# A change to a kernel

A Trainium2 kernel in raw Bass. Each change is traced through the code before it is run; then its result is given, and at the end why.

## The inputs

The reference program's inputs, by name, type and shape:

~~~text
x: float32 [4, 128, 64, 160]
L0_conv_w1: float32 [128, 128]
L0_conv_b1: float32 [128]
L0_conv_g1: float32 [128]
L0_conv_be1: float32 [128]
L0_conv_m1: float32 [128]
L0_conv_v1: float32 [128]
L0_conv_off_w: float32 [27, 256, 3, 3]
L0_conv_off_b: float32 [27]
L0_conv_dcn_w: float32 [128, 128, 3, 3]
L0_conv_dcn_b: float32 [128]
L0_conv_g2: float32 [128]
L0_conv_be2: float32 [128]
L0_conv_m2: float32 [128]
L0_conv_v2: float32 [128]
L1_conv_kernel_td: float32 [128, 1, 9, 128]
L1_conv_kernel_dt: float32 [128, 1, 9, 128]
L1_conv_kernel_lr: float32 [128, 1, 9, 128]
L1_conv_kernel_rl: float32 [128, 1, 9, 128]
~~~

## The kernel

This version passes the check below. Parts that the changes do not touch are left out, as marked.

~~~python
from contextlib import ExitStack
import numpy as np
import concourse.bass as bass
from concourse import mybir
F32 = mybir.dt.float32
F32R = mybir.dt.float32r
I32 = mybir.dt.int32
U32 = mybir.dt.uint32
ALU = mybir.AluOpType
ACT = mybir.ActivationFunctionType
B, C, H, W = 4, 128, 64, 160
WP = W + 2
P = 128
PIX = H * WP
TILES = PIX // P
GROUPS = TILES // 3
GW = 3 * P
TAPS = 9
TG = 24
FLIP = TG * 512
FEAT = (H + 2) * WP + 2
FRONT = WP + 1
NTR = FRONT + FLIP
BACKS = (0, WP, 1, WP + 1)
N_EDGE = 40
CH = 27
BR = 4
BANDS = H // BR
SH, SW = H + 8, W + 8
XR = 8
FREE = 1
EPS = 1e-5
N_CONST = P + P + 2 * TILES + 2 * TAPS + 2 + 3 * CH
assert PIX % P == 0 and TILES % 3 == 0 and TILES % CH == 0
def shape_constants():
    c = np.zeros((P, N_CONST), np.float32)
    at = 0
    c[:, at:at + P] = np.eye(P, dtype=np.float32)
    at += P
    c[:, at:at + P] = np.kron(np.eye(32), np.full((4, 4), 0.25)).astype(np.float32)
    at += P
    pos = np.arange(TILES)[None, :] * P + np.arange(P)[:, None]
    c[:, at:at + 2 * TILES] = np.stack([pos // WP, pos % WP], -1).reshape(P, -1)
    at += 2 * TILES
    tap = np.arange(TAPS)
    c[:, at:at + 2 * TAPS] = np.stack([tap // 3 - 1, tap % 3 - 1], -1).reshape(-1)
    at += 2 * TAPS
    c[:, at:at + 2] = [H, W]
    at += 2
    for kx in range(3):
        for o in range(CH):
            c[32 * kx + o, at + CH * kx + o] = 1.0
    return c
def build(nc, x, consts, params, w1t, offw, offb, dcnw, sweepw, out):
    tables = [nc.dram_tensor(f"table{n}", (rows, 4 * C), F32, kind="Internal").ap()
              for n, rows in enumerate((NTR, NTR, 2 * NTR))]
    table_of = [(tables[0], 0), (tables[1], 0), (tables[2], 0), (tables[2], NTR)]
    x_pos = nc.dram_tensor("x_pos", (P, B * PIX), F32, kind="Internal").ap()
    feat_pos = nc.dram_tensor("feat_pos", (P, B * PIX), F32, kind="Internal").ap()
    mid_pos = nc.dram_tensor("mid_pos", (P, B * PIX), F32, kind="Internal").ap()
    wts_d = nc.dram_tensor("wts_d", (P, B * TILES * TAPS * 4), F32, kind="Internal").ap()
    idx_d = nc.dram_tensor("idx_d", (P, B * TILES * TAPS), U32, kind="Internal").ap()
    mid_img = mid_pos.rearrange("p (b h w) -> p b h w", b=B, w=WP)
    with ExitStack() as ctx:
        def sb(name, shape, dt=F32):
            return ctx.enter_context(nc.sbuf_tensor(name, shape, dt))
        def sem(name):
            return ctx.enter_context(nc.semaphore(name))
        cst = sb("cst", [P, N_CONST])
        prm = sb("prm", [P, 10])
        w1_sb = sb("w1_sb", [P, C])
        offw_sb = sb("offw_sb", [P, 6, 96])
        offb_sb = sb("offb_sb", [P, CH])
        dcn_sb = sb("dcn_sb", [P, TAPS, C])
        bn = sb("bn", [P, 8])
        at = 0
        ident = cst[:, at:at + P]
        at += P
        avg4 = cst[:, at:at + P]
        at += P
        yx_of = cst[:, at:at + 2 * TILES].rearrange("p (t v) -> p t v", v=2)
        at += 2 * TILES
        tap_yx = cst[:, at:at + 2 * TAPS]
        at += 2 * TAPS
        last_yx = cst[:, at:at + 2]
        at += 2
        select = cst[0:96, at:at + 3 * CH].rearrange("p (a o) -> p a o", a=3)
        inv1, inv2, c1, c2 = (bn[:, k:k + 1] for k in (2, 3, 4, 5))
        stat = sb("stat", [P, 2 * BANDS, 6])
        mv = sb("mv", [P, 2])
        dev = sb("dev", [P, 4])
        norm = sb("norm", [P, 2, 2])
        SHARED = CH * 149 + GW + 2 + 2048
        arena = sb("arena", [P, FLIP + FEAT + SHARED])
        def carve(start):
            at = [start]
            def part(n):
                a = arena[:, at[0]:at[0] + n]
                at[0] += n
                assert at[0] <= FLIP + FEAT + SHARED
                return a
            return part
        part = carve(0)
# ... lines 104 to 107 left out
        part = carve(FLIP + FEAT)
        ysb = part(GW + 2)
        off = part(CH * 27).rearrange("p (t o) -> p t o", o=27)
        pyx = part(CH * 18)
        fl_f = part(CH * 18)
        gt = part(CH * 18)
        mask = part(CH * 9)
        wa, wb = gt[:, 0:CH * 9], gt[:, CH * 9:CH * 18]
        wout = part(CH * 36)
        ridx = part(CH * 9)
        stage = part(2 * 512).rearrange("p (s n) -> p s n", s=2)
        tband = part(2 * 512).rearrange("p (s t c) -> p s t c", s=2, c=C)
        part = carve(0)
        state = part(2 * SH * SW).rearrange("p (b h w) -> p b h w", b=2, w=SW)
        wstage = part(TAPS * C)
        xres_flat = part(2 * XR * W)
        xres = xres_flat.rearrange("p (s r w) -> p s r w", s=2, w=W)
# ... lines 125 to 132 left out
        corners = sb("corners", [P, 3, TAPS, 4 * C])
        wts = sb("wts", [P, 3, TAPS, 4])
# ... lines 135 to 139 left out
        def bank(name, shape):
            return ctx.enter_context(nc.psum_tensor(name, shape, F32))
        pt = [bank(f"pt{u}", [P, 512]) for u in range(3)]
        pacc = bank("pacc", [P, 512])
        pa = bank("pa", [P, 512])
        pb = bank("pb", [P, 512])
        pl = bank("pl", [P, 512])
        pc = bank("pc", [P, 512])
        const_in = sem("const_in")
# ... lines 149 to 171 left out
        y_ready = sem("y_ready")
        sel_mm = sem("sel_mm")
        off_done = sem("off_done")
# ... lines 175 to 185 left out
        blended = sem("blended")
# ... lines 187 to 209 left out
        V_STEPS, H_STEPS = H - 1, W - 1
        NXR = H // XR
        LAST = B * GROUPS
        def before(g, j):
            return (g, j - 1) if j else (g - 1, 2)
        def program(e, loop):
            def alone(parts):
                for _, part in parts:
                    part()
            def group(g, items=([], [], []), first=False, hooks=((), (), ())):
                for j in range(3):
                    e.tile(g, j, first and j == 0, first, hooks[j], items[j])
            def later(parts):
                return [(at + 4.5, part) for at, part in parts]
# ... lines 224 to 242 left out
            def groups(g0, n, items):
                cuts = [0, *(g - g0 for g in (GROUPS, 2 * GROUPS) if g0 < g < g0 + n), n]
                for start, stop in zip(cuts, cuts[1:]):
                    if g0 + start == GROUPS:
                        e.gate(1, 2)
                    with loop(start, stop) as i:
                        group(i + g0, items(i))
            def three_offsets(b, c, i):
                return [e.offsets(b, c, 3 * i + q) for q in range(3)]
            def finish_first():
                for g in range(3):
                    group(g, three_offsets(0, 1, g), first=(g == 0))
                e.weights(0, 1)
                with loop(0, 3) as i:
                    group(i + 3, three_offsets(0, 2, i))
                e.save_weights(0, 1)
                e.weights(0, 2)
# ... lines 260 to 272 left out
                    def offsets_and_rows(i):
                        parts = three_offsets(b, c, i)
                        if c < 2:
                            parts[0] = parts[0] + e.table_rows(b, i + 3 * c)
                        else:
                            for j in range(2):
                                parts[j] = parts[j] + e.table_rows(b, 2 * i + (6 + j))
                        return parts
# ... lines 281 to 284 left out
            def row_hooks(p, sweep, t0, n, tiles):
                sub = [(lambda q=q: e.row_step(p, sweep, t0 + q, (q + V_STEPS * sweep) % 2),
                        lambda q=q: e.row_rest(p, sweep, t0 + q, (q + V_STEPS * sweep) % 2)) for q in range(n)]
                return [sub[n * t // tiles:n * (t + 1) // tiles] for t in range(tiles)]
            def col_hooks(p, sweep, t0, n):
                sub = [(lambda q=q: e.col_step(p, sweep, t0 + q, (q + H_STEPS * sweep) % 2), lambda: None)
                       for q in range(n)]
                return [sub[n * t // 3:n * (t + 1) // 3] for t in range(3)]
# ... lines 293 to 357 left out
        def hook_spots(n):
            return [4] if n == 1 else [9 * (i + 1) // n - 1 for i in range(n)]
        class Idle:
            def nothing(self, *a):
                pass
            def no_parts(self, *a):
                return []
# ... lines 365 to 368 left out
        def row_count(p, sweep, t):
            return t + (2 * p + sweep) * V_STEPS
        def col_count(p, sweep, t):
            return t + (2 * p + sweep - 2) * H_STEPS
        def row_at(sweep, t):
            return bass.ds(t + 5, 1) if sweep == 0 else bass.ds(t * -1 + (4 + H - 2), 1)
        def col_at(sweep, t):
            return bass.ds(t + 5, 1) if sweep == 2 else bass.ds(t * -1 + (4 + W - 2), 1)
        block = ctx.enter_context(nc.Block())
        @block.sync
        def _(sp):
            class Loads(Idle):
                def start(self):
                    for count in (feat_done, y_ready, off_done, sel_mm):
                        sp.sem_inc(count, FREE)
                    sp.sem_inc(tband_ready, 2)
                    for count in (*raw_saved, *tband_saved, *out_saved, *mid_saved):
                        sp.sem_inc(count, 16 * FREE)
                    sp.dma_start(cst[:], consts).then_inc(const_in, 16)
                    sp.dma_start(prm[:], params).then_inc(const_in, 16)
                    sp.dma_start(w1_sb[:], w1t).then_inc(const_in, 16)
                    sp.dma_start(offw_sb[:], offw).then_inc(const_in, 16)
                    sp.dma_start(offb_sb[:], offb.partition_broadcast(P)).then_inc(const_in, 16)
                    sp.dma_start(dcn_sb[:], dcnw).then_inc(const_in, 16)
                    sp.wait_ge(zeroed, 1)
                    for corner, back in enumerate(BACKS):
                        for lo, hi in ((0, FRONT - back), (NTR - back, NTR)):
                            for r in range(lo, hi, P):
                                n = min(P, hi - r)
                                for rows, row0 in table_of:
                                    sp.dma_start(rows[row0 + r:row0 + r + n, corner * C:(corner + 1) * C],
                                                 tband[0:n, 0, 0]).then_inc(edge_saved, 16)
                def gate(self, b, c):
                    sp.wait_ge(wout_saved, 16 * (3 * b + c + 1))
                    sp.wait_ge(iout_saved, 16 * (3 * b + c + 1))
                    sp.wait_ge(feat_saved, 16 * (b + 1))
                    for s in range(4):
                        sp.wait_ge(raw_saved[s], 64 * (b + 1) + 16 * FREE)
                def store_mid(self, g, j):
                    sp.wait_ge(mid_ready, 3 * g + (j + 1))
                    sp.dma_start(mid_pos[:, bass.ds(g * GW + j * P, P)], mid[:, j, :]).then_inc(mid_saved[j], 16)
                def tile(self, g, j, first, first_group, hooks, items):
                    if not first_group:
                        sp.wait_ge(blended, 81 * g + 27 * (j - 2))
                    sp.dma_start(wts[:, j], wts_d[:, bass.ds(g * 108 + j * 36, 36)].rearrange("p (k c) -> p k c", c=4)).then_inc(wts_in[j], 16)
                    if not first_group:
                        sp.wait_ge(fetched[j], 144 * g)
                    sp.dma_start(idx[:, j], idx_d[:, bass.ds(g * 27 + j * 9, 9)]).then_inc(idx_in[j], 16)
                    if not first_group:
                        self.store_mid(g - 1, j)
                    sp.dma_start(res[:, j, 0, :], feat_pos[:, bass.ds(g * GW + j * P, P)]).then_inc(res_in[j], 16)
                    sp.dma_start(res[:, j, 1, :], x_pos[:, bass.ds(g * GW + j * P, P)]).then_inc(res_in[j], 16)
                def last_tile(self):
                    for j in range(3):
                        self.store_mid(LAST - 1, j)
                def sweep_weights(self, p, sweep):
                    sp.wait_ge(pads_zero, 1)
                    if sweep < 2:
                        sp.wait_ge(wstage_split, 2 * (2 * p + sweep))
                    if sweep == 0 and p:
                        sp.wait_ge(col_mm, H_STEPS * 2 * p)
                    if sweep == 2:
# ... lines 431 to 438 left out
                def sweep_end(self, p, im):
                    sp.wait_ge(col_mm, 2 * H_STEPS * (p + 1))
                    with sp.Fori(0, NXR // 2) as i:
                        for s in range(2):
                            sp.wait_ge(out_saved[s], 16 * i + 16 * ((NXR // 2) * (2 * p + im) + FREE))
                            sp.dma_start(xres[:, s], mid_img[:, 2 * p + im, bass.ds((2 * i + s) * XR, XR), 0:W]).then_inc(xres_in[s], 16)
                def end(self):
                    for s in range(2):
                        sp.wait_ge(out_saved[s], 16 * ((NXR // 2) * B + FREE))
            program(Loads(), sp.Fori)
        @block.gpsimd
        def _(pool):
            class Gathers(Idle):
                def start(self):
                    pool.memset(flip, 0.0).then_inc(flip_zero, 1)
                def gate(self, b, c):
                    self.table = table_of[b][0]
                    if b == 0:
                        pool.wait_ge(edge_saved, 16 * N_EDGE)
                    for s in range(2):
                        pool.wait_ge(tband_saved[s], 64 * (TG // 2) * (b + 1 if b < 2 else B) + 16 * FREE)
                def tile(self, g, j, first, first_group, hooks, items):
                    pool.wait_ge(idx_in[j], 16 * g + 16)
                    if not first_group:
                        pool.wait_ge(pt_mm, 9 * g + (3 * j - 6))
                    pool.sem_inc(fetch_begun, 1)
                    for k in range(TAPS):
                        pool.indirect_dma_start(
                            out=corners[:, j, k, :], out_offset=None, in_=self.table,
                            in_offset=bass.IndirectOffsetOnAxis(ap=idx[:, j, k:k + 1], axis=0)).then_inc(fetched[j], 16)
            program(Gathers(), pool.Fori)
        @block.tensor
        def _(pe):
            def group_average(n):
                for k in range(2):
                    pe.wait_ge(stat_step, 5 * n + 1 + 2 * k)
                    src = mv[:, 0:1] if k == 0 else dev[:, 1:2]
                    pe.matmul(pa[:, k:k + 1], avg4, src, start=True, stop=True).then_inc(avg_mm, 1)
            def turn(g, j, u, first):
                pe.wait_ge(blended, 81 * g + (27 * j + 9 * (u + 1)))
                if not first:
                    pe.wait_ge(samp_ready, 9 * g + (3 * j + u - 2))
                for k in range(3):
                    mm = pe.transpose(pt[u][:, k * P:(k + 1) * P], corners[:, j, 3 * u + k, 0:C], ident)
                mm.then_inc(pt_mm, 1)
            def product(g, j, u):
                pe.wait_ge(samp_ready, 9 * g + (3 * j + u + 1))
                if u == 0:
                    pe.wait_ge(pre_ready, 3 * g + j)
                for k in range(3):
                    mm = pe.matmul(pacc[:, 0:P], dcn_sb[:, 3 * u + k, :], samp[:, u, k, :],
                                   start=(u == 0 and k == 0), stop=(u == 2 and k == 2))
                mm.then_inc(acc_mm, 1)
            class Products(Idle):
                def start(self):
                    pe.wait_ge(const_in, 96)
                def image_norm(self, b):
                    pe.wait_ge(off_done, GROUPS * b + FREE)
                    group_average(b)
                    pe.wait_ge(stat_step, 5 * b + 4)
                    pe.wait_ge(norm_ready, b + 1)
                def band(self, b, i, q):
                    def products(s):
                        n = 4 * i + (BANDS * b + 2 * q + s)
                        pe.wait_ge(f_ready, n + 1)
                        pe.wait_ge(feat_done, n + FREE)
                        for h, ps in enumerate((pa, pb)):
                            mm = pe.matmul(ps[:, 0:2 * W], w1_sb[:], fband[:, s, 2 * h:2 * h + 2, :], start=True, stop=True)
                        mm.then_inc(feat_mm, 1)
                    return [(1.8, lambda: products(0)), (3.2, lambda: products(1))]
                def save_feat(self, b):
                    pe.wait_ge(feat_done, BANDS * (b + 1) + FREE)
                def table_rows(self, b, m):
                    def turn_rows(s, ps):
                        pe.wait_ge(staged, 2 * m + (TG * b + s + 1))
                        pe.wait_ge(tband_ready, 2 * m + (TG * b + s + 1))
                        for t in range(4):
                            mm = pe.transpose(ps[:, t * P:(t + 1) * P], stage[:, s, t * P:(t + 1) * P], ident)
                        mm.then_inc(turned, 1)
                    return [(1.2, lambda: turn_rows(0, pl)), (2.2, lambda: turn_rows(1, pc))]
                def offsets(self, b, c, i):
                    n = i + (GROUPS * b + 9 * c)
                    def convolve():
                        pe.wait_ge(y_ready, n + FREE)
                        for k in range(6):
                            src = (flip, feat)[k // 3]
                            mm = pe.matmul(pa[0:96, 0:GW + 2], offw_sb[:, k, :], src[:, bass.ds(i * GW + (9 * c * GW + (k % 3) * WP), GW + 2)],
                                           start=(k == 0), stop=(k == 5))
                        mm.then_inc(conv_mm, 1)
                    def add_taps():
                        pe.wait_ge(y_ready, n + (1 + FREE))
                        pe.wait_ge(off_done, n + FREE)
                        for t in range(3):
                            for kx in range(3):
                                mm = pe.matmul(pb[:, t * CH:(t + 1) * CH], ysb[0:96, t * P + kx:t * P + kx + P], select[:, kx, :],
                                               start=(kx == 0), stop=(kx == 2))
                        mm.then_inc(sel_mm, 1)
                    return [(-0.4, convolve), (3.4, add_taps)]
                def tile(self, g, j, first, first_group, hooks, items):
                    lag = [] if first else [
                        (-0.5, lambda: turn(*before(g, j), 2, first_group and j == 1)),
                        (0.5, lambda: product(*before(g, j), 1)),
                        (1.5, lambda: product(*before(g, j), 2))]
                    own = [(2.9, lambda: turn(g, j, 0, first)), (5.9, lambda: turn(g, j, 1, first)),
                           (6.5, lambda: product(g, j, 0))]
                    spots = hook_spots(len(hooks))
                    ahead = [(spots[i - 1] + 0.1 if i else -1.0,
                              lambda i=i: hooks[i][0]()) for i in range(len(hooks))]
                    for _, piece in sorted(lag + own + ahead + items, key=lambda at: at[0]):
                        piece()
                def last_tile(self):
                    turn(LAST - 1, 2, 2, False)
                    product(LAST - 1, 2, 1)
                    product(LAST - 1, 2, 2)
                def state_norm(self, p, im):
                    pe.wait_ge(off_done, GROUPS * B + FREE)
                    pe.wait_ge(tband_ready, TG * B + 2)
                    group_average(B + 2 * p + im)
                def sweep_weights(self, p, sweep):
                    if sweep < 2:
                        pe.wait_ge(wstage_split, 2 * (2 * p + sweep + 1))
                    elif sweep == 2:
                        pe.wait_ge(wstage_in, 16 * (3 * p + 3))
                    else:
                        pe.wait_ge(wleft_in, 16 * (p + 1))
                def row_step(self, p, sweep, t, par):
                    n = row_count(p, sweep, t)
                    pe.wait_ge(row_hi_ready, n + (p + 1))
                    for part in range(3):
                        if part == 2:
                            pe.wait_ge(row_lo_ready, n + (p + 1))
                        for k in range(TAPS):
                            mm = pe.matmul((pl, pc)[par][:, 0:2 * W], (sw_lo if part == 1 else sw_hi)[:, k, :],
                                           (row_lo if part == 2 else row_hi)[:, :, k:k + W],
                                           start=(part == 0 and k == 0), stop=(part == 2 and k == TAPS - 1))
                    mm.then_inc(row_mm, 1)
                def col_step(self, p, sweep, t, par):
                    n = col_count(p, sweep, t)
                    pe.wait_ge(col_ready, n + (p + 1))
                    for k in range(TAPS):
                        mm = pe.matmul(pl[:, 0:2 * H], wcol[sweep - 2].rearrange("p (k o) -> p k o", o=C)[:, k, :], col[:, par, :, k:k + H],
                                       start=(k == 0), stop=(k == TAPS - 1))
                    mm.then_inc(col_mm, 1)
            program(Products(), pe.Fori)
        @block.scalar
        def _(act):
            def root(n):
                act.wait_ge(stat_step, 5 * n + 4)
                act.activation(dev[:, 3:4], dev[:, 2:3], ACT.Sqrt).then_inc(std_done, 1)
            def scale_corner(g, j, u):
                if u == 0:
                    act.wait_ge(wts_in[j], 16 * g + 16)
                    act.wait_ge(fetched[j], 144 * g + 144)
                for k in range(3 * u, 3 * u + 3):
                    op = act.activation(corners[:, j, k, 0:C], corners[:, j, k, 0:C], ACT.Copy, scale=wts[:, j, k, 0:1])
                op.then_inc(scaled, 1)
            def keep_samples(g, j, u, first):
                act.wait_ge(pt_mm, 9 * g + (3 * j + u + 1))
                if not first:
                    act.wait_ge(acc_mm, 9 * g + (3 * j + u - 2))
                act.copy(samp[:, u].rearrange("p k n -> p (k n)"), pt[u][:, 0:3 * P]).then_inc(samp_ready, 1)
            def normalize(g, j):
                act.wait_ge(acc_mm, 9 * g + (3 * j + 3))
                if not (isinstance(g, int) and g == 0):
                    act.wait_ge(mid_ready, 3 * g + (j - 2))
                act.activation(pre[:, j], pacc[:, 0:P], ACT.Identity, bias=c2, scale=inv2).then_inc(pre_ready, 1)
            class Activations(Idle):
                def start(self):
                    act.wait_ge(bn_step, 1)
                    act.activation(bn[:, 6:8], bn[:, 0:2], ACT.Sqrt).then_inc(bn_step, 1)
                    act.wait_ge(bn_step, 5)
                def begin(self, b):
                    act.wait_ge(zeroed, 1)
                    if b:
                        act.wait_ge(wout_saved, 48 * b)
                        act.wait_ge(calc, 14 * 3 * b)
                def load(self, b, at, q, second):
                    if second:
                        for s in range(2):
                            act.wait_ge(raw_saved[2 * q + s], 16 * at + 16 * (4 * b + FREE))
                    else:
                        act.wait_ge(raw_used, 4 * at + (16 * b + 2 * q + 1))
                    for s in range(2):
                        rows = bass.ds(at * 16 + (8 * q + 4 * s), BR)
                        act.dma_start(raw[:, 2 * q + s, :, 0:W], x[b, :, rows, :]).then_inc(raw_in[2 * q + s], 16)
                def statistics(self, b, i, q):
                    def loads():
                        if q == 0:
                            self.load(b, 2 * i, 0, False)
                        if q < 3:
                            self.load(b, 2 * i + (q + 1) // 2, (q + 1) % 2, False)
                    return [(-2, loads)]
                def image_norm(self, b):
                    root(b)
                    act.wait_ge(norm_ready, b + 1)
                    act.wait_ge(feat_saved, 16 * b)
                    act.wait_ge(conv_mm, GROUPS * b)
                    act.wait_ge(raw_used, 16 * (b + 1) + 3)
                    if b == 0:
                        act.wait_ge(flip_zero, 2)
                        act.wait_ge(edge_saved, 16 * N_EDGE)
                def band_load(self, b, i):
                    def loads():
                        self.load(b, i, 0, True)
                        self.load(b, i, 1, True)
                    return [(-2, loads)]
                def band(self, b, i, q):
                    def normalize_bands():
                        for s in range(2):
# ... lines 648 to 651 left out
                            act.activation(fband[:, s], raw[:, slot, :, 0:W], ACT.Identity, bias=norm[:, 0, 1:2],
                                           scale=norm[:, 0, 0:1]).then_inc(f_ready, 1)
                        for s in range(2):
                            slot = 2 * q + s
                            act.wait_ge(f_ready, 4 * i + (BANDS * b + 2 * q + s + 1))
                            act.dma_start(x_pos[:, bass.ds(i * 16 * WP + (b * PIX + (8 * q + 4 * s) * WP), BR * WP)],
                                          raw[:, slot].rearrange("p r w -> p (r w)")).then_inc(raw_saved[slot], 16)
                    def keep_feat(s):
                        act.wait_ge(feat_mm, 4 * i + (BANDS * b + 2 * q + s + 1))
                        for h, ps in enumerate((pa, pb)):
                            rows = feat[:, bass.ds((i * 16 + (8 * q + 4 * s + 2 * h + 1)) * WP, 2 * WP)].rearrange("p (r w) -> p r w", w=WP)
                            op = act.activation(rows[:, :, 1:1 + W], ps[:, 0:2 * W].rearrange("p (r w) -> p r w", w=W),
                                                ACT.Identity, bias=c1, scale=inv1)
                        op.then_inc(feat_done, 1)
                    return [(0.5, normalize_bands), (2.6, lambda: keep_feat(0)), (4.0, lambda: keep_feat(1))]
                def save_feat(self, b):
                    act.wait_ge(feat_done, BANDS * (b + 1) + FREE)
                    act.dma_start(feat_pos[:, b * PIX:(b + 1) * PIX], feat[:, WP + 1:WP + 1 + PIX]).then_inc(feat_saved, 16)
                    for s in range(2):
                        act.wait_ge(tband_saved[s], 64 * (TG // 2) * b + 16 * FREE)
                def table_rows(self, b, m):
                    def keep_rows(s, ps):
                        act.wait_ge(turned, 2 * m + (TG * b + s + 3))
                        act.wait_ge(tband_saved[s], 64 * m + (64 * (TG // 2) * b + 16 * FREE))
                        act.copy(tband[:, s].rearrange("p t c -> p (t c)"), ps[:, 0:512]).then_inc(tband_ready, 1)
                    def store_rows(s):
                        act.wait_ge(tband_ready, 2 * m + (TG * b + s + 3))
                        for corner, back in enumerate(BACKS):
                            table, row0 = table_of[b]
                            rows = table[bass.ds(m * 1024 + (row0 + FRONT - back + 512 * s), 512), corner * C:(corner + 1) * C]
                            act.dma_start(rows.rearrange("(t p) c -> p t c", p=P), tband[:, s]).then_inc(tband_saved[s], 16)
                    return [(1.6, lambda: keep_rows(0, pl)), (2.7, lambda: keep_rows(1, pc)),
                            (2.8, lambda: store_rows(0)), (3.6, lambda: store_rows(1))]
                def offsets(self, b, c, i):
                    n = i + (GROUPS * b + 9 * c)
                    def keep_taps():
                        act.wait_ge(conv_mm, n + 1)
                        act.wait_ge(sel_mm, n + FREE)
                        act.copy(ysb[0:96, :], pa[0:96, 0:GW + 2]).then_inc(y_ready, 1)
                    return [(2.2, keep_taps)]
                def offsets_begin(self, b):
                    for s in range(4):
                        act.wait_ge(raw_saved[s], 64 * (b + 1) + 16 * FREE)
                def weights(self, b, c):
                    act.wait_ge(off_done, GROUPS * b + 9 * (c + 1) + FREE)
                    act.wait_ge(calc, 14 * (3 * b + c))
                    act.activation(mask.rearrange("p (t k) -> p t k", k=9), off[:, :, 18:27], ACT.Sigmoid).then_inc(mask_ready, 1)
                def save_weights(self, b, c):
                    act.wait_ge(wout_ready, 2 * (3 * b + c + 1))
                    t0 = b * TILES + c * CH
                    act.dma_start(wts_d[:, t0 * 36:(t0 + CH) * 36], wout).then_inc(wout_saved, 16)
                    act.dma_start(idx_d[:, t0 * 9:(t0 + CH) * 9], iout[:]).then_inc(iout_saved, 16)
                def tile(self, g, j, first, first_group, hooks, items):
                    pieces = [(-1, lambda: scale_corner(g, j, 0)), (0.3, lambda: scale_corner(g, j, 1)),
                              (0.4, lambda: scale_corner(g, j, 2)), (3.5, lambda: keep_samples(g, j, 0, first)),
                              (6.4, lambda: keep_samples(g, j, 1, first))]
                    if not first:
                        pieces += [(-0.2, lambda: keep_samples(*before(g, j), 2, first_group and j == 1)),
                                   (2.5, lambda: normalize(*before(g, j)))]
                    spots = hook_spots(len(hooks))
                    pieces += [(spots[i] + 0.1, hooks[i][0]) for i in range(len(hooks))] + items
                    for _, piece in sorted(pieces, key=lambda at: at[0]):
                        piece()
                def last_tile(self):
                    keep_samples(LAST - 1, 2, 2, False)
                    normalize(LAST - 1, 2)
                def state_load(self, p, im):
                    act.wait_ge(pads_zero, 1)
                    if p:
                        act.wait_ge(out_ready, NXR * (im + 1))
                    for j in range(3):
                        act.wait_ge(mid_saved[j], 16 * (GROUPS * (2 * p + im + 1) + FREE))
                    act.dma_start(state[:, im, 4:4 + H, 4:4 + W], mid_img[:, 2 * p + im, :, 0:W]).then_inc(state_in[im], 16)
                def state_norm(self, p, im):
                    root(B + 2 * p + im)
                def normalize_state(self, p, im, k):
                    if im == 0:
                        act.wait_ge(norm_ready, B + 2 * p + 1)
                        rows = state[:, im, 4 + k * H // 4:4 + (k + 1) * H // 4, 4:4 + W]
                        act.activation(rows, rows, ACT.Identity, bias=norm[:, im, 1:2], scale=norm[:, im, 0:1]).then_inc(state_norm, 1)
                def col_step(self, p, sweep, t, par):
                    n = col_count(p, sweep, t)
                    act.wait_ge(col_ready, n + (p + 2))
                    act.copy(state[:, :, 4:4 + H, col_at(sweep, t)].rearrange("p b h w -> p b (h w)"),
                             col[:, 1 - par, :, 4:4 + H]).then_inc(col_kept, 1)
                def sweep_end(self, p, im):
                    with act.Fori(0, NXR // 2) as i:
                        for s in range(2):
                            act.wait_ge(out_ready, 2 * i + (NXR * (2 * p + im) + s + 1))
                            act.dma_start(out[2 * p + im, :, bass.ds((2 * i + s) * XR, XR), :], xres[:, s]).then_inc(out_saved[s], 16)
            program(Activations(), act.Fori)
        @block.vector
        def _(dve):
            def group_norm(n, im):
# ... lines 746 to 748 left out
                dve.wait_ge(avg_mm, 2 * n + 1)
                dve.tensor_tensor(dev[:, 0:1], mv[:, 0:1], pa[:, 0:1], ALU.subtract).then_inc(stat_step, 1)
                dve.wait_ge(stat_step, s0 + 2)
                dve.scalar_tensor_tensor(out=dev[:, 1:2], in0=dev[:, 0:1], scalar=dev[:, 0:1], in1=mv[:, 1:2],
                                         op0=ALU.mult, op1=ALU.add).then_inc(stat_step, 1)
                dve.wait_ge(avg_mm, 2 * n + 2)
                dve.tensor_scalar(dev[:, 2:3], pa[:, 1:2], EPS, None, ALU.add).then_inc(stat_step, 1)
                dve.wait_ge(std_done, n + 1)
                dve.reciprocal(norm[:, im, 0:1], dev[:, 3:4]).then_inc(stat_step, 1)
# ... lines 758 to 760 left out
            def rows_and_weights(b, c):
                done = [14 * (3 * b + c)]
                def link(op):
                    done[0] += 1
                    op.then_inc(calc, 1)
                    dve.wait_ge(calc, done[0])
                t3 = lambda a: a.rearrange("p (t k) -> p t k", t=CH)
                yx = pyx.rearrange("p (m v) -> p m v", v=2)
                link(dve.tensor_tensor(pyx.rearrange("p (t k v) -> p t k v", t=CH, v=2),
                                       off[:, :, 0:18].rearrange("p t (k v) -> p t k v", v=2),
                                       yx_of[:, c * CH:(c + 1) * CH, :].unsqueeze(2).to_broadcast([P, CH, TAPS, 2]), ALU.add))
                link(dve.tensor_tensor(t3(pyx), t3(pyx), tap_yx.unsqueeze(1).to_broadcast([P, CH, 18]), ALU.add))
                link(dve.scalar_tensor_tensor(out=yx, in0=yx, scalar=-1.0,
                                              in1=last_yx.unsqueeze(1).to_broadcast([P, CH * TAPS, 2]),
                                              op0=ALU.max, op1=ALU.min))
                link(dve.tensor_copy(fl_i[:], pyx))
# ... lines 777 to 781 left out
                link(dve.scalar_tensor_tensor(out=ridx, in0=fl[:, :, 0], scalar=float(WP), in1=fl[:, :, 1],
                                              op0=ALU.mult, op1=ALU.add))
                n = 3 * b + c
                dve.wait_ge(iout_saved, 16 * n)
                dve.tensor_scalar(iout[:], ridx, float(table_of[b][1] + FRONT + WP + 1), None, ALU.add).then_inc(wout_ready, 1)
                dve.wait_ge(mask_ready, n + 1)
                dve.wait_ge(wout_saved, 16 * n)
# ... lines 789 to 791 left out
                link(dve.tensor_tensor(wq[:, :, 3], yx[:, :, 0], wa, ALU.mult))
                dve.tensor_tensor(wq[:, :, 2], wa, wq[:, :, 3], ALU.subtract)
                link(dve.tensor_tensor(wq[:, :, 1], yx[:, :, 0], wb, ALU.mult))
                dve.tensor_tensor(wq[:, :, 0], wb, wq[:, :, 1], ALU.subtract).then_inc(wout_ready, 1)
                dve.wait_ge(wout_ready, 2 * (n + 1))
                dve.sem_inc(calc, 1)
            def finish_tile(g, j):
                dve.wait_ge(pre_ready, 3 * g + (j + 1))
                dve.wait_ge(res_in[j], 32 * g + 32)
                dve.tensor_tensor(pre[:, j], pre[:, j], res[:, j, 0], ALU.add).then_inc(pre_sum, 1)
                dve.wait_ge(pre_sum, 3 * g + (j + 1))
                dve.wait_ge(mid_saved[j], 16 * g + 16 * FREE)
                dve.scalar_tensor_tensor(out=mid[:, j], in0=pre[:, j], scalar=0.0, in1=res[:, j, 1],
                                         op0=ALU.max, op1=ALU.add).then_inc(mid_ready, 1)
            def blend(g, j, u, c):
                for k in range(3):
                    if c > 1:
                        dve.wait_ge(blended, 81 * g + (27 * j + 9 * u + 3 * (c - 2) + k + 1))
                    tap = corners[:, j, 3 * u + k, :]
                    dve.scalar_tensor_tensor(out=tap[:, 0:C], in0=tap[:, c * C:(c + 1) * C],
                                             scalar=wts[:, j, 3 * u + k, c:c + 1], in1=tap[:, 0:C],
                                             op0=ALU.mult, op1=ALU.add).then_inc(blended, 1)
            class Vectors(Idle):
                def start(self):
                    dve.memset(arena[:, FLIP + FEAT:FLIP + FEAT + SHARED], 0.0).then_inc(zeroed, 1)
                    dve.sem_inc(raw_used, 3)
                    dve.sem_inc(flipped, 2)
                    dve.sem_inc(turned, 2)
                    dve.wait_ge(const_in, 96)
                    pr = prm[:].rearrange("p (l v) -> p l v", v=5)
                    dve.tensor_scalar(bn[:, 0:2], pr[:, :, 4], EPS, None, ALU.add).then_inc(bn_step, 1)
                    dve.wait_ge(bn_step, 2)
                    dve.reciprocal(bn[:, 0:2], bn[:, 6:8]).then_inc(bn_step, 1)
# ... lines 825 to 828 left out
                    for l in range(2):
                        op = dve.scalar_tensor_tensor(out=bn[:, 4 + l:5 + l], in0=bn[:, 6 + l:7 + l], scalar=bn[:, 2 + l:3 + l],
                                                      in1=pr[:, l, 2:3], op0=ALU.mult, op1=ALU.add)
                    op.then_inc(bn_step, 1)
                    dve.memset(feat, 0.0).then_inc(flip_zero, 1)
# ... lines 834 to 836 left out
                def statistics(self, b, i, q):
                    def band_stats(s):
                        dve.wait_ge(raw_in[2 * (q % 2) + s], 32 * i + 16 * (8 * b + q // 2 + 1))
                        for h in range(2):
                            op = dve.bn_stats(stat[:, bass.ds(16 * i + (4 * q + 2 * s + h), 1), :].rearrange("p a s -> p (a s)"),
                                              raw[:, 2 * (q % 2) + s, 2 * h:2 * h + 2, 0:W])
                        op.then_inc(raw_used, 1)
                    return [(3.5, lambda: band_stats(0)), (4.5, lambda: band_stats(1))]
                def image_norm(self, b):
                    dve.wait_ge(raw_used, 16 * (b + 1) + 3)
                    group_norm(b, 0)
                    dve.wait_ge(conv_mm, GROUPS * b)
                    dve.wait_ge(wout_saved, 48 * b)
                    if b == 0:
                        dve.wait_ge(flip_zero, 2)
                def band(self, b, i, q):
                    def flip_band(s):
                        dve.wait_ge(f_ready, 4 * i + (BANDS * b + 2 * q + s + 1))
                        rows = flip[:, bass.ds((i * 16 + (8 * q + 4 * s + 1)) * WP, BR * WP)].rearrange("p (r w) -> p r w", w=WP)
                        dve.tensor_copy(rows[:, :, 1:1 + W], fband[:, s, :, ::-1]).then_inc(flipped, 1)
                    return [(1.5, lambda: flip_band(0)), (3.5, lambda: flip_band(1))]
                def save_feat(self, b):
                    dve.wait_ge(flipped, 2 + BANDS * (b + 1))
                def table_rows(self, b, m):
                    def stage_rows(s):
                        dve.wait_ge(turned, 2 * m + (TG * b + s + 1))
                        dve.tensor_copy(stage[:, s, :], flip[:, bass.ds(m * 1024 + s * 512, 512)]).then_inc(staged, 1)
                    return [(0.1, lambda: stage_rows(0)), (1.1, lambda: stage_rows(1))]
                def offsets(self, b, c, i):
                    def add_bias():
                        dve.wait_ge(sel_mm, i + (GROUPS * b + 9 * c + 1 + FREE))
                        dve.tensor_tensor(off[:, bass.ds(3 * i, 3), :], pb[:, 0:3 * CH].rearrange("p (t o) -> p t o", t=3),
                                          offb_sb[:].unsqueeze(1).to_broadcast([P, 3, CH]), ALU.add).then_inc(off_done, 1)
                    return [(9, add_bias)]
                def offsets_begin(self, b):
                    for s in range(4):
                        dve.wait_ge(raw_saved[s], 64 * (b + 1) + 16 * FREE)
                    dve.wait_ge(feat_mm, BANDS * (b + 1))
                def weights(self, b, c):
                    dve.wait_ge(off_done, GROUPS * b + 9 * (c + 1) + FREE)
                    rows_and_weights(b, c)
                def tile(self, g, j, first, first_group, hooks, items):
                    spots = hook_spots(len(hooks))
                    for phase in range(9):
                        u, c = phase // 3, phase % 3 + 1
                        for i, spot in enumerate(spots):
                            if spot == phase:
                                hooks[i][0]()
                        if c == 1:
                            dve.wait_ge(scaled, 9 * g + (3 * j + u + 1))
                        blend(g, j, u, c)
                        for i, spot in enumerate(spots):
                            if spot == phase:
                                hooks[i][1]()
                        for at, part in items:
                            if phase <= at < phase + 1:
                                part()
                    if not first:
                        finish_tile(*before(g, j))
                    for at, part in items:
                        if at >= 9:
                            part()
                def last_tile(self):
                    finish_tile(LAST - 1, 2)
# ... lines 901 to 913 left out
                def state_stats(self, p, im, k):
                    def two_rows(m):
                        dve.wait_ge(state_in[im], 16 * (p + 1))
                        dve.bn_stats(stat[:, m, :], state[:, im, 2 * m + 4:2 * m + 6, 4:4 + W]).then_inc(state_stats, 1)
                    return [(0.5 + 0.75 * (m - k * 11), lambda m=m: two_rows(m)) for m in range(k * 11, min(k * 11 + 11, H // 2))]
                def state_norm(self, p, im):
                    dve.wait_ge(state_stats, (H // 2) * (2 * p + im + 1))
                    group_norm(B + 2 * p + im, im)
                def normalize_state(self, p, im, k):
                    if im == 1:
                        dve.wait_ge(norm_ready, B + 2 * p + 2)
                        rows = state[:, im, 4 + k * H // 4:4 + (k + 1) * H // 4, 4:4 + W]
                        dve.tensor_scalar(rows, rows, norm[:, 1, 0:1], norm[:, 1, 1:2], ALU.mult, ALU.add).then_inc(state_norm, 1)
                def first_row(self, p):
                    n = 2 * V_STEPS * p
                    dve.wait_ge(state_norm, 8 * (p + 1))
                    if p:
                        dve.wait_ge(row_mm, n)
                    row = state[:, :, 4, 4:4 + W]
                    dve.tensor_scalar(row_hi[:, :, 4:4 + W], row, 1.0, None, ALU.mult).then_inc(row_hi_ready, 1)
                    self.leave(row, n + (p + 1))
                def leave(self, row, n):
                    dve.wait_ge(row_hi_ready, n)
                    dve.tensor_tensor(row_lo[:, :, 4:4 + W], row, row_hi[:, :, 4:4 + W].bitcast(F32),
                                      ALU.subtract).then_inc(row_lo_ready, 1)
                def sweep_weights(self, p, sweep):
# ... lines 940 to 945 left out
                    taps = wstage.rearrange("p (k o) -> p k o", o=C)
                    dve.tensor_copy(sw_hi[:], taps).then_inc(wstage_split, 1)
                    dve.wait_ge(wstage_split, 2 * w + 1)
                    dve.tensor_tensor(sw_lo[:], taps, sw_hi[:].bitcast(F32), ALU.subtract).then_inc(wstage_split, 1)
                def new_row(self, out, sweep, t, par):
                    row = state[:, :, row_at(sweep, t), 4:4 + W].rearrange("p b h w -> p b (h w)")
                    return dve.scalar_tensor_tensor(out=row if out is None else out, in0=(pl, pc)[par][:, 0:2 * W].rearrange("p (b w) -> p b w", b=2),
                                                    scalar=0.0, in1=row, op0=ALU.max, op1=ALU.add)
                def row_step(self, p, sweep, t, par):
                    n = row_count(p, sweep, t)
                    dve.wait_ge(row_mm, n + 1)
                    self.new_row(row_hi[:, :, 4:4 + W], sweep, t, par).then_inc(row_hi_ready, 1)
                def row_rest(self, p, sweep, t, par):
                    n = row_count(p, sweep, t)
                    self.new_row(None, sweep, t, par).then_inc(row_new, 1)
                    dve.wait_ge(row_new, n + 1)
                    self.leave(state[:, :, row_at(sweep, t), 4:4 + W].rearrange("p b h w -> p b (h w)"), n + (p + 2))
                def turn_corner(self, p):
                    dve.wait_ge(row_new, 2 * V_STEPS * (p + 1))
                    if p:
                        dve.wait_ge(col_mm, 2 * H_STEPS * p)
                        dve.wait_ge(col_kept, 2 * H_STEPS * p + 2)
                    dve.tensor_copy(col[:, 0, :, 4:4 + H], state[:, :, 4:4 + H, 4]).then_inc(col_ready, 1)
                def col_step(self, p, sweep, t, par):
                    n = col_count(p, sweep, t)
                    old = state[:, :, 4:4 + H, col_at(sweep, t)].rearrange("p b h w -> p b (h w)")
                    dve.wait_ge(col_mm, n + 1)
                    dve.wait_ge(col_kept, n + 1)
                    dve.scalar_tensor_tensor(out=col[:, 1 - par, :, 4:4 + H], in0=pl[:, 0:2 * H].rearrange("p (b h) -> p b h", b=2),
                                             scalar=0.0, in1=old, op0=ALU.max, op1=ALU.add).then_inc(col_ready, 1)
                def sweep_end(self, p, im):
                    dve.wait_ge(col_kept, 2 * H_STEPS * (p + 1) + 2)
                    with dve.Fori(0, NXR // 2) as i:
                        for s in range(2):
                            dve.wait_ge(xres_in[s], 16 * i + 16 * ((NXR // 2) * (2 * p + im) + 1))
                            dve.tensor_tensor(xres[:, s], xres[:, s], state[:, im, bass.ds((2 * i + s) * XR + 4, XR), 4:4 + W],
                                              ALU.add).then_inc(out_ready, 1)
            program(Vectors(), dve.Fori)
def kernel(x, L0_conv_w1, L0_conv_b1, L0_conv_g1, L0_conv_be1, L0_conv_m1, L0_conv_v1, L0_conv_off_w, L0_conv_off_b,
           L0_conv_dcn_w, L0_conv_dcn_b, L0_conv_g2, L0_conv_be2, L0_conv_m2, L0_conv_v2, L1_conv_kernel_td,
           L1_conv_kernel_dt, L1_conv_kernel_lr, L1_conv_kernel_rl):
    import concourse.bacc as bacc
    from concourse.bass_utils import run_bass_kernel_spmd
    offw = np.zeros((C, 2, 3, 3, 32), np.float32)
    offw[..., :CH] = np.asarray(L0_conv_off_w).reshape(CH, 2, C, 3, 3).transpose(2, 1, 3, 4, 0)
    arrays = {
        "x": np.asarray(x),
        "consts": shape_constants(),
        "params": np.stack([np.asarray(a) for a in (
            L0_conv_b1, L0_conv_g1, L0_conv_be1, L0_conv_m1, L0_conv_v1,
            L0_conv_dcn_b, L0_conv_g2, L0_conv_be2, L0_conv_m2, L0_conv_v2)], 1),
        "w1t": np.asarray(L0_conv_w1).T,
        "offw": offw.reshape(C, 6, 96),
        "offb": np.asarray(L0_conv_off_b),
        "dcnw": np.asarray(L0_conv_dcn_w).reshape(C, C, TAPS).transpose(1, 2, 0),
        "sweepw": np.stack([np.asarray(a)[:, 0].transpose(2, 1, 0) for a in (
            L1_conv_kernel_td, L1_conv_kernel_dt, L1_conv_kernel_lr, L1_conv_kernel_rl)], 1),
    }
    nc = bacc.Bacc("TRN2", target_bir_lowering=False, num_devices=1)
    args, ins = [], {}
    for name, a in arrays.items():
        a = np.ascontiguousarray(a)
        ins[f"in_{name}"] = a
        args.append(nc.dram_tensor(f"in_{name}", a.shape, mybir.dt.from_np(a.dtype), kind="ExternalInput").ap())
    args.append(nc.dram_tensor("out_0", (B, C, H, W), F32, kind="ExternalOutput").ap())
    build(nc, *args)
    r = run_bass_kernel_spmd(nc, [ins], core_ids=[0])
    return np.asarray(r.results[0]["out_0"])
~~~

## The check

Each version is built for the chip and then run in the instruction-level simulator with its race detector on. The run must end, and the outputs must be finite and agree with the reference within bounds. A version can fail by a data race, a semaphore race, a deadlock, NaN or inf, wrong values, a read of memory that it has not written, or a refusal by the build. The simulator fills memory that was never written with NaN and refuses most reads of bytes that still belong to an earlier tile. The race detector takes semaphore waits and drains, with what follows from them, as order. Queue order serves between TensorE's matmuls and transposes, except in the row-tile case below; on another engine it does not order a compute instruction's write after an earlier compute instruction's read, whatever the distance. It also counts as data races, when nothing orders them, two engines on one PSUM bank and 32-partition quadrant, reads included; two matmuls from different row tiles of one tiling mode into one bank and quadrant; and two Pool instructions in which different Q7 cores both read or both write the same 16 partitions, the cores being counted from each operand's start partition. A wait on an engine's compute instruction covers its earlier compute instructions. Most reads of SBUF or PSUM bytes last written under another tensor's name are refused, padding included.

## Change 1, to the kernel above

~~~diff
--- before.py
+++ after.py
@@ -30,7 +30,7 @@
 XR = 8
 FREE = 1
 EPS = 1e-5
-N_CONST = P + P + 2 * TILES + 2 * TAPS + 2 + 3 * CH
+N_CONST = P + P + 2 * TILES + 2 * TAPS + 2
 assert PIX % P == 0 and TILES % 3 == 0 and TILES % CH == 0
 def shape_constants():
     c = np.zeros((P, N_CONST), np.float32)
@@ -46,10 +46,6 @@
     c[:, at:at + 2 * TAPS] = np.stack([tap // 3 - 1, tap % 3 - 1], -1).reshape(-1)
     at += 2 * TAPS
     c[:, at:at + 2] = [H, W]
-    at += 2
-    for kx in range(3):
-        for o in range(CH):
-            c[32 * kx + o, at + CH * kx + o] = 1.0
     return c
 def build(nc, x, consts, params, w1t, offw, offb, dcnw, sweepw, out):
     tables = [nc.dram_tensor(f"table{n}", (rows, 4 * C), F32, kind="Internal").ap()
@@ -70,7 +66,7 @@
         prm = sb("prm", [P, 10])
         w1_sb = sb("w1_sb", [P, C])
         offw_sb = sb("offw_sb", [P, 6, 96])
-        offb_sb = sb("offb_sb", [P, CH])
+        offb_sb = sb("offb_sb", [P, 1])
         dcn_sb = sb("dcn_sb", [P, TAPS, C])
         bn = sb("bn", [P, 8])
         at = 0
@@ -83,8 +79,6 @@
         tap_yx = cst[:, at:at + 2 * TAPS]
         at += 2 * TAPS
         last_yx = cst[:, at:at + 2]
-        at += 2
-        select = cst[0:96, at:at + 3 * CH].rearrange("p (a o) -> p a o", a=3)
         inv1, inv2, c1, c2 = (bn[:, k:k + 1] for k in (2, 3, 4, 5))
         stat = sb("stat", [P, 2 * BANDS, 6])
         mv = sb("mv", [P, 2])
@@ -388,7 +382,7 @@
                     sp.dma_start(prm[:], params).then_inc(const_in, 16)
                     sp.dma_start(w1_sb[:], w1t).then_inc(const_in, 16)
                     sp.dma_start(offw_sb[:], offw).then_inc(const_in, 16)
-                    sp.dma_start(offb_sb[:], offb.partition_broadcast(P)).then_inc(const_in, 16)
+                    sp.dma_start(offb_sb[:], offb).then_inc(const_in, 16)
                     sp.dma_start(dcn_sb[:], dcnw).then_inc(const_in, 16)
                     sp.wait_ge(zeroed, 1)
                     for corner, back in enumerate(BACKS):
@@ -525,15 +519,16 @@
                             mm = pe.matmul(pa[0:96, 0:GW + 2], offw_sb[:, k, :], src[:, bass.ds(i * GW + (9 * c * GW + (k % 3) * WP), GW + 2)],
                                            start=(k == 0), stop=(k == 5))
                         mm.then_inc(conv_mm, 1)
-                    def add_taps():
+                    def turn_taps():
                         pe.wait_ge(y_ready, n + (1 + FREE))
                         pe.wait_ge(off_done, n + FREE)
                         for t in range(3):
                             for kx in range(3):
-                                mm = pe.matmul(pb[:, t * CH:(t + 1) * CH], ysb[0:96, t * P + kx:t * P + kx + P], select[:, kx, :],
-                                               start=(kx == 0), stop=(kx == 2))
+                                part = slice(32 * kx, 32 * kx + CH)
+                                mm = pe.transpose(pb[:, (3 * t + kx) * CH:(3 * t + kx + 1) * CH],
+                                                  ysb[part, t * P + kx:t * P + kx + P], ident[part, part])
                         mm.then_inc(sel_mm, 1)
-                    return [(-0.4, convolve), (3.4, add_taps)]
+                    return [(-0.4, convolve), (3.4, turn_taps)]
                 def tile(self, g, j, first, first_group, hooks, items):
                     lag = [] if first else [
                         (-0.5, lambda: turn(*before(g, j), 2, first_group and j == 1)),
@@ -687,7 +682,7 @@
                     def keep_taps():
                         act.wait_ge(conv_mm, n + 1)
                         act.wait_ge(sel_mm, n + FREE)
-                        act.copy(ysb[0:96, :], pa[0:96, 0:GW + 2]).then_inc(y_ready, 1)
+                        act.activation(ysb[0:96, :], pa[0:96, 0:GW + 2], ACT.Identity, bias=offb_sb[0:96, :]).then_inc(y_ready, 1)
                     return [(2.2, keep_taps)]
                 def offsets_begin(self, b):
                     for s in range(4):
@@ -863,11 +858,11 @@
                         dve.tensor_copy(stage[:, s, :], flip[:, bass.ds(m * 1024 + s * 512, 512)]).then_inc(staged, 1)
                     return [(0.1, lambda: stage_rows(0)), (1.1, lambda: stage_rows(1))]
                 def offsets(self, b, c, i):
-                    def add_bias():
+                    def add_taps():
                         dve.wait_ge(sel_mm, i + (GROUPS * b + 9 * c + 1 + FREE))
-                        dve.tensor_tensor(off[:, bass.ds(3 * i, 3), :], pb[:, 0:3 * CH].rearrange("p (t o) -> p t o", t=3),
-                                          offb_sb[:].unsqueeze(1).to_broadcast([P, 3, CH]), ALU.add).then_inc(off_done, 1)
-                    return [(9, add_bias)]
+                        dve.tensor_reduce(off[:, bass.ds(3 * i, 3), :], pb[:, 0:9 * CH].rearrange("p (t k o) -> p t o k", t=3, k=3),
+                                          mybir.AxisListType.X, ALU.add).then_inc(off_done, 1)
+                    return [(9, add_taps)]
                 def offsets_begin(self, b):
                     for s in range(4):
                         dve.wait_ge(raw_saved[s], 64 * (b + 1) + 16 * FREE)
@@ -988,6 +983,8 @@
     from concourse.bass_utils import run_bass_kernel_spmd
     offw = np.zeros((C, 2, 3, 3, 32), np.float32)
     offw[..., :CH] = np.asarray(L0_conv_off_w).reshape(CH, 2, C, 3, 3).transpose(2, 1, 3, 4, 0)
+    offb = np.zeros((P, 1), np.float32)
+    offb[:CH, 0] = np.asarray(L0_conv_off_b)
     arrays = {
         "x": np.asarray(x),
         "consts": shape_constants(),
@@ -996,7 +993,7 @@
             L0_conv_dcn_b, L0_conv_g2, L0_conv_be2, L0_conv_m2, L0_conv_v2)], 1),
         "w1t": np.asarray(L0_conv_w1).T,
         "offw": offw.reshape(C, 6, 96),
-        "offb": np.asarray(L0_conv_off_b),
+        "offb": offb,
         "dcnw": np.asarray(L0_conv_dcn_w).reshape(C, C, TAPS).transpose(1, 2, 0),
         "sweepw": np.stack([np.asarray(a)[:, 0].transpose(2, 1, 0) for a in (
             L1_conv_kernel_td, L1_conv_kernel_dt, L1_conv_kernel_lr, L1_conv_kernel_rl)], 1),
~~~

### Trace

1. Hunks in order.
- `N_CONST` loses `3 * CH` columns: `cst` shrinks by 81 columns.
- `shape_constants` no longer fills the selection matrix.
- `offb_sb` goes from `[P, CH]` to `[P, 1]`.
- The view `select` is removed.
- The load of `offb_sb` drops `partition_broadcast`; still one increment of 16 on `const_in`.
- TensorE `add_taps` becomes `turn_taps`: nine transposes into PSUM bank `pb`, reading `ysb[part, ...]` and `ident[part, part]`; waits on `y_ready` and `off_done` and the increment of `sel_mm` stay.
- ScalarE `keep_taps` becomes an Identity activation with `bias=offb_sb[0:96, :]`, from `pa` into `ysb`.
- VectorE `add_bias` becomes a `tensor_reduce` from `pb[:, 0:9 * CH]` into `off`; `sel_mm` and `off_done` as before.
- The host builds `offb` as `(P, 1)`, with the bias in rows 0..26 and zeros below.

2. Constants. TILES = 64·162/128 = 81. New `N_CONST` = 128 + 128 + 162 + 18 + 2 = 438. `last_yx` is `cst[:, 436:438]`, the last two columns, which `c[:, at:at + 2] = [H, W]` fills. The only printed use of `select` was the removed matmul. Host array and SBUF tensor both take their width from `N_CONST`, so they agree.

3. The count on `const_in`. Six DMAs at 16 each give 96, and `pe.wait_ge(const_in, 96)` and `dve.wait_ge(const_in, 96)` are unchanged. The source `(128, 1)` and the destination `[128, 1]` match, one four-byte element per partition, and all 128 partitions are written.

4. Is the new ScalarE read of `offb_sb` ordered after its load? The read moved from VectorE to ScalarE, which has no wait on `const_in`. Its `start` has `act.wait_ge(bn_step, 1)`. The first increment of `bn_step` is the `dve.tensor_scalar(bn[:, 0:2], ...)` that follows `dve.wait_ge(const_in, 96)`. A second chain runs through `act.wait_ge(conv_mm, n + 1)`, whose matmuls follow `pe.wait_ge(const_in, 96)`. Either chain orders the read. The bias is a `[96, 1]` float32 SBUF pointer starting at partition 0, like the input `pa[0:96]` and the output `ysb[0:96]`, which is a form ScalarE takes.

5. Values. `offw` places output o of tap column kx at array column 32·kx + o, so `pa` partition 32·kx + o holds the partial sum for kx. The bias is nonzero only on partitions 0..26, that is kx = 0, so each (pixel, o) receives it once. The transpose for (t, kx) takes `ysb[32kx:32kx+27, t·128+kx : t·128+kx+128]` to 128 partitions by 27 columns at column (3t + kx)·27. The reduce views columns as `(t k o)` with t = 3, k = 3, o = 27, index t·81 + k·27 + o = (3t + k)·27 + o, and sums over k as the innermost axis. That is the sum the three accumulating matmuls formed. Columns read from `ysb` reach 2·128 + 2 + 128 = 386 = GW + 2, inside the part. Columns written in `pb` reach 9·27 = 243, below 512. The reduce reads exactly columns 0..242, all written in the same trip, with a single PSUM input and an SBUF output of shape 3 × 27. Were the transposes to land properly, the numbers would be right.

6. Semaphores around `pb` and `ysb`, with n = i + 27b + 9c and FREE = 1; `y_ready`, `off_done` and `sel_mm` start at 1.
- n = 0: ScalarE waits `conv_mm` ≥ 1 and `sel_mm` ≥ 1, writes `ysb`, `y_ready` becomes 2. TensorE waits `y_ready` ≥ 2 and `off_done` ≥ 1, transposes, `sel_mm` becomes 2. VectorE waits `sel_mm` ≥ 2, reduces, `off_done` becomes 2.
- n = 1: ScalarE waits `sel_mm` ≥ 2, so the reads of `ysb` in trip 0 are over. TensorE waits `off_done` ≥ 2, so the reduce of trip 0 has left `pb`.
- n = 50: waits of 51 and 51 on ScalarE, 52 and 51 on TensorE, 52 on VectorE.
- n = 107: TensorE waits 109 and 108, VectorE 109, and `off_done` ends at 109 = `GROUPS * B + FREE`, the value `state_norm` waits for.
No wait or increment went away with the replaced blocks. Only the last transpose carries `then_inc(sel_mm, 1)`; a wait on an engine's compute instruction covers its earlier compute instructions under the check. The cross-engine traffic on `pb` and `ysb` is therefore ordered.

7. The transposes against one another. For t = 0:
- kx = 0: `ysb[0:27, 0:128]`, `ident[0:27, 0:27]`, out `pb[:, 0:27]`.
- kx = 1: `ysb[32:59, 1:129]`, `ident[32:59, 32:59]`, out `pb[:, 27:54]`.
- kx = 2: `ysb[64:91, 2:130]`, `ident[64:91, 64:91]`, out `pb[:, 54:81]`.
The Trainium skill, "TensorE: Matmul & The Clock Gate", states that a transpose is a matmul, that the row of the tile position comes from the partition where the SBUF operands start, and that small-K matmuls sliced at 32i land in distinct row groups and run concurrently. Here K = 27 fits one 32-row group, and the starts 0, 32, 64 are legal positions, the same for both operands. The three instructions have the same shape, so one tiling mode, and three different row tiles. The old matmuls read `ysb[0:96, ...]` from partition 0 every time, so they shared one tile position and queue order served.

8. Do they meet in one bank and quadrant? `pb` is `[P, 512]` float32, one 2 KiB bank. Each output spans all 128 partitions, so each touches all four quadrants. The Trainium skill, "PSUM — Partial Sum Buffer", states that different row tiles cannot access one bank at the same time, that software must synchronise them, and that such writes raised the collision error from four fp32 columns up; disjoint columns do not help. These write 27 columns each. Is there a wait between them? The two `pe.wait_ge` lines stand before `for t in range(3)`, and the loop body holds only `pe.transpose`; no increment, wait or drain separates kx = 0 from kx = 1. The check excludes queue order across row tiles and names this pair as a data race. The conflict arises at n = 0, between the first and second transposes, and recurs eight times in each of the 108 trips.

9. Remaining places. The neighbours of `turn_taps` on TensorE (`turn` into `pt[u]`, `product` into `pacc`, `convolve` into `pa`, `turn_rows` into `pl` and `pc`) write other banks. The band matmuls into `pb` precede the offsets of an image through `pe.wait_ge(feat_done, ...)` in `save_feat`, and follow the previous image through `pe.wait_ge(off_done, GROUPS * b + FREE)` in `image_norm`. The transposes have float32 input and float32 output, so the pairing rule for 2-byte elements and the odd width 27 do not apply. SBUF use shrinks. Parts of `program`, `prepare_alone` and `prepare_between` are left out; the loop in step 7 is printed whole and does not depend on them.

10. Weighing. Shapes, start partitions and dtypes give no printed ground for a refusal by the build, though the 27-row transpose at partitions 32 and 64 is a new form and leaves a small risk. Values and cross-engine order hold. The unordered writes from row tiles 0, 32 and 64 into bank `pb` are certain on every schedule and are met in the first `offsets` trip. The version should fail with a data race, as a PSUM bank conflict between consecutive transposes.

Verdict before the run: it fails with a data race (chance of passing: 5 in 100).

### Result

The version failed with a data race.

~~~text
PsumBankConflict: PSUM bank conflict (core 0): PE WRITE(pb) and the earlier PE WRITE(pb) both use PSUM bank 5, partitions 0-31, and nothing orders them: the earlier instruction is PE instruction #49 and engine PE is only synchronized with PE instructions through #48. PSUM collision: two Tensor Engine matmuls from different row tiles (stationary operands at SBUF partitions 0 and 32, tiling mode 32x128) write the same PSUM bank quadrant (partitions 0-127 and 0-127) without ordering. The PE array runs different row tiles of one tiling mode concurrently; on trn2 this is NRT error 1004 (PSUM_COLLISION) at 4 or more fp32 columns per matmul and silently wrong sums at 1-2 columns.
Prior Instruction I-7108 :  PE Matmult wait:S[off_done]>=R[PE_tmp_7059] out=[dt.float32@pb_set:[[512, 128], [1, 27]]] in=[dt.float32@cst_set:[[438, 27], [1, 27]], dt.float32@arena_set+22982:[[29439, 27], [1, 128]]] start_tensor_calc=True stop_tensor_calc=True is_transpose=True tile_size=(32, 128) tile_position=(0, 0) 
Current Instruction I-7109 :  PE Matmult out=[dt.float32@pb_set+27:[[512, 128], [1, 27]]] in=[dt.float32@cst_set+14048:[[438, 27], [1, 27]], dt.float32@arena_set+965031:[[29439, 27], [1, 128]]] start_tensor_calc=True stop_tensor_calc=True is_transpose=True tile_size=(32, 128) tile_position=(32, 0) 
~~~

## Trying a fix

Steps 7 and 8 found it: I-7108 at `tile_position=(0, 0)` and I-7109 at `(32, 0)` both write `pb`, bank 5, without order. All nine instructions need one row tile: matmuls from partition 0 over K = 96, with 27 identity columns picking each tap, need no selection matrix.

~~~diff
--- before.py
+++ after.py
@@ -525,7 +525,7 @@
                         for t in range(3):
                             for kx in range(3):
-                                part = slice(32 * kx, 32 * kx + CH)
-                                mm = pe.transpose(pb[:, (3 * t + kx) * CH:(3 * t + kx + 1) * CH],
-                                                  ysb[part, t * P + kx:t * P + kx + P], ident[part, part])
+                                mm = pe.matmul(pb[:, (3 * t + kx) * CH:(3 * t + kx + 1) * CH],
+                                               ysb[0:96, t * P + kx:t * P + kx + P], ident[0:96, 32 * kx:32 * kx + CH],
+                                               start=True, stop=True)
                         mm.then_inc(sel_mm, 1)
                     return [(-0.4, convolve), (3.4, turn_taps)]
~~~

Every operand now starts at partition 0 with K = 96, as in the passing `add_taps`, so queue order serves. Columns 32·kx to 32·kx + 26 of `ident` pick the same rows; all 96 rows of `ysb` are written and finite. `start=True` clears bits, not the data of earlier columns, and nothing accumulates. Counts are unchanged. The remaining risk is the still untested four-dimensional `tensor_reduce` and the per-partition bias, both of small weight. Chance of passing: 90 in 100.

The patched version passed the check.

The pass confirms the shared row tile, the Identity bias and the `tensor_reduce`; the patched version was not run on a chip. It cures the fault without added waits and keeps the change's removal of `select`. Given up are the transposes. "All nine instructions need one row tile" goes too far: a semaphore wait between writes from different row tiles would also order them.

## Why change 1 failed

The rule that decides the case is in the message and in the Trainium skill, "PSUM — Partial Sum Buffer": different row tiles of one tiling mode must not write one bank and quadrant without software ordering, even at disjoint columns. Before the change, both operands of each matmul into `pb` in `add_taps` started at partition 0, so one row tile and queue order protected them.

A chip would meet this fault too (not run): the same page reports error 1004 from four fp32 columns up, and these writes are 27 wide.

The trace in hindsight. Steps 7 and 8 decided the case and hold. The message does not print n, so the first trip, claimed in step 8, is likely. The doubt in step 10 about a refusal of the 27-row transposes is settled: the version was built. The bias, the column layout and the reduce of step 5 went into the outputs of the patched version, which agreed with the reference; the values of the transposes themselves were not compared. The order of the band matmuls in step 9 rested on left-out lines of `program`.

To carry over. When a change slices matmul or transpose operands so that they start at different 32-partition offsets, work out the row tile of each instruction. Check that writes from different row tiles of one tiling mode go to different PSUM banks or quadrants, or are ordered by a semaphore wait or a drain.
